# A change to a kernel

A Trainium2 kernel in raw Bass. Each change is traced through the code before it is run; then its result is given, and at the end why.

## The inputs

From the reference program:

~~~python
kernel_name = 'mk_seq_preln_d1_jaxref_r4_29c9e0'
_drawn_inputs = setup_inputs
def setup_inputs(seed: int=0):
    np.random.seed(seed)
    _w = jnp.asarray
    def _L0_attn_setup():
        import jax, jax.numpy as jnp
        import numpy as np
        NUM_HEADS = 16
        def _l2_normalize_complex(z):
            n = jnp.sqrt(jnp.sum(jnp.abs(z) ** 2, axis=-1, keepdims=True))
            return z / n
        key = jax.random.key(seed)
        k1, k2, k3, k4 = jax.random.split(key, 4)
        B, S, D = (4, 1024, 512)
        scale = 1.0 / np.sqrt(D)
        return {'x': jax.random.normal(k1, (B, S, D), dtype=jnp.float32), 'W_q': jax.random.normal(k2, (D, D), dtype=jnp.float32) * scale, 'W_kv': jax.random.normal(k3, (D, D), dtype=jnp.float32) * scale, 'W_o': jax.random.normal(k4, (D, D), dtype=jnp.float32) * scale}
    _L0_attn_in = _L0_attn_setup()
    def _L0_ffn_setup():
        import jax, jax.numpy as jnp
        import numpy as np
        B, S, H, I = (1, 64, 512, 1536)
        def _quantized_matmul(x, w, scale):
            wq = w.astype(jnp.float8_e4m3fn).astype(x.dtype)
            y = jnp.einsum('bsi,io->bso', x, wq)
            return y * scale
        key = jax.random.key(seed)
        ks = jax.random.split(key, 7)
        return {'x': jax.random.normal(ks[0], (B, S, H), dtype=jnp.float32), 'gate_w': jax.random.normal(ks[1], (H, I), dtype=jnp.float32) * 0.02, 'up_w': jax.random.normal(ks[2], (H, I), dtype=jnp.float32) * 0.02, 'down_w': jax.random.normal(ks[3], (I, H), dtype=jnp.float32) * 0.02, 'gate_scale': jax.random.uniform(ks[4], (I,), dtype=jnp.float32, minval=0.5, maxval=1.5), 'up_scale': jax.random.uniform(ks[5], (I,), dtype=jnp.float32, minval=0.5, maxval=1.5), 'down_scale': jax.random.uniform(ks[6], (H,), dtype=jnp.float32, minval=0.5, maxval=1.5)}
    _L0_ffn_in = _L0_ffn_setup()
    _d = {'L0_attn_x': _L0_attn_in['x'], 'L0_attn_W_q': _L0_attn_in['W_q'], 'L0_attn_W_kv': _L0_attn_in['W_kv'], 'L0_attn_W_o': _L0_attn_in['W_o'], 'L0_ffn_gate_w': _L0_ffn_in['gate_w'], 'L0_ffn_up_w': _L0_ffn_in['up_w'], 'L0_ffn_down_w': _L0_ffn_in['down_w'], 'L0_ffn_gate_scale': _L0_ffn_in['gate_scale'], 'L0_ffn_up_scale': _L0_ffn_in['up_scale'], 'L0_ffn_down_scale': _L0_ffn_in['down_scale']}
    _x0 = _d['L0_attn_x']
    _d['L0_attn_x'] = jax.random.normal(jax.random.fold_in(jax.random.key(seed), 1), (4, 512, 512), dtype=_x0.dtype)
    del _x0
    return _d
def setup_inputs(seed=0):
    import zlib
    import numpy as np
    out = dict(_drawn_inputs(seed))
    spreads = {}
    factors = {}
    for name, (base, spread) in spreads.items():
        noise = np.random.default_rng([zlib.crc32(name.encode()), seed]).standard_normal(out[name].shape)
        drawn = base * np.exp(spread * noise) if base else spread * noise
        out[name] = jnp.asarray(drawn.astype(out[name].dtype))
    for name, factor in factors.items():
        out[name] = (out[name] * factor).astype(out[name].dtype)
    return out
~~~

## The kernel

This version passes the check below. Parts that the changes do not touch are left out, as marked.

~~~python
import numpy as np
import concourse.bass as bass
from concourse import mybir
from contextlib import ExitStack
F32 = mybir.dt.float32
F32R = mybir.dt.float32r
F16 = mybir.dt.float16
BF16 = mybir.dt.bfloat16
U16 = mybir.dt.uint16
ALU = mybir.AluOpType
ACT = mybir.ActivationFunctionType
AX = mybir.AxisListType
P = 128
NB = 4
NT = 4
KT = 4
D = 512
NI = 12
NH = 16
HD = 32
EPS = 1e-5
def constants():
# ... lines 23 to 30 left out
    fwd = np.zeros((P, 2, 64))
    inv = np.zeros((P, 2, 2, P))
    for h in range(4):
        r = slice(HD * h, HD * h + HD)
        fwd[r, 0, 16 * h:16 * h + 16] = fre
        fwd[r, 1, 16 * h:16 * h + 16] = fim
# ... lines 37 to 43 left out
    return (np.concatenate([fwd.reshape(P, -1), ident], 1).astype(np.float32),
            np.concatenate([inv.reshape(P, -1), tri, ones], 1).astype(np.float32))
class Line:
    def __init__(self, sem):
        self.sem, self.n, self.q = sem, 0, []
    def do(self, fn, *after, mark=True):
        self.q.append((fn, after, mark))
        if mark:
            self.n += 1
        return (self.sem, self.n)
    def run(self, eng):
        for fn, after, mark in self.q:
            for sem, value in after:
                eng.wait_ge(sem, value)
            ins = fn(eng)
            if mark:
                ins.then_inc(self.sem, 1)
def build(nc, x, xT, w_q, w_kv, woT, gate_w, up_w, down_w, gs_d, us_d, ds_d, cst_d, cst2_d, out):
    ctx = ExitStack()
    with ctx:
        def sb(name, shape, dt):
            return ctx.enter_context(nc.sbuf_tensor(name, shape, dt))
        def sem(name):
            return ctx.enter_context(nc.semaphore(name))
        cst = sb("cst", [P, 256], F32)
        gu = sb("gu", [P, 3, 8, 512], F16)
        dw = sb("dw", [P, NI, 512], F32R)
        wf = sb("wf", [P, 2, 2, KT, 512], F32R)
        wo = sb("wo", [P, 2, KT, 512], F32R)
        xTr = sb("xTr", [P, 2, 512], F32)
        xTs = sb("xTs", [P, 2, KT, 512], F32R)
        qk = sb("qk", [P, NT, 2, 512], F32)
        ks = sb("ks", [P, 2, NT, 512], F16)
        tu = sb("tu", [P, 2, 512], F32)
        pT = sb("pT", [P, 2, 512], F32R)
        h = sb("h", [P, 2, NT, 512], F32)
        hT = sb("hT", [P, 2, 2, KT, 512], F16)
        fu = sb("fu", [P, 2, 2, 512], F32R)
        sl = sb("sl", [P, 2, 512], F32)
        ff = sb("ff", [P, 2, 512], F32)
        ds = sb("ds", [P, 512], F32)
# ... lines 85 to 91 stand in the diff
        S = sb("S", [P, NT, 32], F32)
        E, Q, y0, ya, yy = (sb(n, [P, NT, 33], F32) for n in ("E", "Q", "y0", "ya", "yy"))
        rv = sb("rv", [P, NT], F32)
        sc = sb("sc", [P, NT, 32], F32)
        E2 = sb("E2", [P, 5, NT], F32)
        wst = sb("wst", [P, 8, 6], F32)
        wmv = sb("wmv", [P, 8, 2], F32)
        fwd = cst[:, 0:128].rearrange("p (a c) -> p a c", a=2)
        ident = cst[:, 128:256]
        cst2 = sl[:, :, :].rearrange("p a n -> p (a n)")[:, 0:768]
        inv = cst2[:, 0:512].rearrange("p (a c) -> p a c", a=4)
        stage = hT[:, 1, :, :, :].rearrange("p a k n -> p (a k n)").bitcast(F32).rearrange("p (s n) -> p s n", s=4)
        raw = [hT[:, 0, :, :, :].rearrange("p a k n -> p (a k n)").bitcast(F32).rearrange("p (s n) -> p s n", s=4),
               gu[:, 1, :, :].rearrange("p k n -> p (k n)").bitcast(F32).rearrange("p (s n) -> p s n", s=4)]
        woR = gu[:, 2, :, :].rearrange("p k n -> p (k n)").bitcast(F32).rearrange("p (s n) -> p s n", s=4)
        def bank(name):
            return ctx.enter_context(nc.psum_tensor(name, [P, 512], F32))
        bd = [bank(f"bd{i}") for i in range(NT)]
        bg, bu = bank("bg"), bank("bu")
        ba = [bank("ba0"), bank("ba1")] + [bg, bu] + bd
        pe, act, dve, pool = (Line(sem(n)) for n in ("s_pe", "s_act", "s_dve", "s_pool"))
        sp = Line(sem("s_sp"))
        sent = {}
        def dma(dst, src, name, *after):
            if name not in sent:
                sent[name] = [sem("d_" + name), 0]
            s = sent[name]
            s[1] += 16
            sp.do(lambda e: e.dma_start(dst, src).then_inc(s[0], 16), *after, mark=False)
            return (s[0], s[1])
        a_free = [[] for _ in ba]
        a_next, a_banks = [0], [8]
        def a_bank():
            i = a_next[0] % a_banks[0]
            a_next[0] += 1
            return i
        xtr_free = [[], []]
        xts_read = []
        t_xts = {}
        t_xtr = {}
        def load_xT(b, k):
            slot = k % 2
            src = xT[P * k:P * k + P, D * b:D * b + D]
            if b == 0:
# ... lines 136 to 145 stand in the diff
                xtr_free[k % 2] = [hi, lo]
            t_xts[b, k] = lo
        t_x = {}
        h_free = [[], []]
        t_mv1 = {}
        mv1_read = []
        def load_x(b):
            for t in range(NT):
                after = h_free[b % 2][t] if h_free[b % 2] else ()
                t_x[b, t] = dma(h[:, b % 2, t, :], x[D * b + P * t:D * b + P * t + P, :], f"x{b % 2}{t}", *after)
        def stats1(b, t):
            st = dve.do(lambda e: e.bn_stats(bst[:, t, :], h[:, b % 2, t, :]), t_x[b, t])
            t_mv1[b, t] = dve.do(lambda e: e.bn_aggr(mv1[:, t, :], bst[:, t, :]), st)
# ... lines 159 to 196 stand in the diff
            b = dve.do(lambda e: e.tensor_tensor(a_ap, a_ap, e_ap, ALU.mult), a)
# ... lines 198 to 211 stand in the diff
                t_sc[b, t] = m
        t_qn = {}
        t_ks = {}
        ks_free = {}
        def head_scale(t, w):
# ... lines 217 to 234 stand in the diff
                    first, last = s == 0 and part == 0, s == t and part == 1
                    c = pe.do(lambda e, s=s, part=part, first=first, last=last: e.matmul(
                        ba[i][:, :], tr16[:, 0 if s == t else 1, :], ks[:, part, s, :], start=first, stop=last),
                        *(([*a_free[i]] + [t_ks[b, t], t_tr16]) if first else []), mark=last)
# ... lines 239 to 255 stand in the diff
        pT_next, pT_bufs = [0], [3]
        pT_at = {}
        t_pT = {}
        def pt_piece(b, t):
            i = a_bank()
            for j in range(KT):
                tp = pe.do(lambda e, j=j: e.transpose(ba[i][:, P * j:P * j + P], qk[:, t, 0, P * j:P * j + P], ident),
                           *([*a_free[i], t_p[b, t]] if j == 0 else []), mark=j == KT - 1)
            qk_free[t, 0] = [tp]
            n = pT_next[0] % pT_bufs[0]
            pT_next[0] += 1
            pT_at[b, t] = n
            dst = pTs[n]
            hi = act.do(lambda e: e.activation(dst[:, 0, :], ba[i][:, :], ACT.Copy), tp, *pT_free[n])
            lo = dve.do(lambda e: e.tensor_tensor(dst[:, 1, :], ba[i][:, :], dst[:, 0, :].bitcast(F32), ALU.subtract), hi)
            a_free[i] = [lo]
            t_pT[b, t] = lo
        t_h = {}
        t_mv2 = {}
        def o_piece(b, t):
            i = a_bank()
            first = True
            src = pTs[pT_at[b, t]]
            for j in range(KT):
                for part_p, part_w in ((0, 0), (0, 1), (1, 0)):
                    last = j == KT - 1 and part_p == 1
                    o = pe.do(lambda e, j=j, part_p=part_p, part_w=part_w, first=first, last=last: e.matmul(
                        ba[i][:, :], src[:, part_p, P * j:P * j + P], wo[:, part_w, j, :], start=first, stop=last),
                        *(([*a_free[i], t_pT[b, t]] + t_wo) if first else []), mark=last)
                    first = False
            pT_free[pT_at[b, t]] = [o]
            hh = h[:, b % 2, t, :]
            t_h[b, t] = dve.do(lambda e: e.tensor_tensor(hh, ba[i][:, :], hh, ALU.add), o, t_x[b, t])
            a_free[i] = [t_h[b, t]]
# ... lines 290 to 299 stand in the diff
        hT_free = [[], []]
        t_hn = {}
        def hn_piece(b, t):
            hn = qk[:, t, 1, :]
            t_hn[b, t] = dve.do(lambda e: e.tensor_scalar(hn, h[:, b % 2, t, :], mv2[:, t, 0:1], E2[:, 4, t:t + 1],
                                                          ALU.subtract, ALU.mult), t_r2[b, t], t_ks[b, t])
        def ht_piece(b, t):
            i = a_bank()
            for k in range(KT):
                tp = pe.do(lambda e, k=k: e.transpose(ba[i][:, P * k:P * k + P], qk[:, t, 1, P * k:P * k + P], ident),
                           *([*a_free[i], t_hn[b, t]] if k == 0 else []), mark=k == KT - 1)
            qk_free[t, 1] = [tp]
            src = ba[i][:, :].rearrange("p (k n) -> p k n", k=KT)
            hi_ap = hT[:, b % 2, 0, :, P * t:P * t + P]
            lo_ap = hT[:, b % 2, 1, :, P * t:P * t + P]
            hi = act.do(lambda e: e.activation(hi_ap, src, ACT.Copy), tp, *hT_free[b % 2])
            lo = dve.do(lambda e: e.tensor_tensor(lo_ap, src, hi_ap, ALU.subtract), hi)
            a_free[i] = [lo]
            t_hT[b, t] = lo
        t_silu = {}
        t_f = {}
        ff_free = [[], []]
        ff_next = [0]
        pending = []
        g_free, u_free = [], []
        fu_free = [[], []]
        t_fu = {}
        def gu_piece(b, i):
            nonlocal g_free, u_free
            c, col = i // 4, P * (i % 4)
            n = b * NI + i
            for w, bk, free in ((0, bg, g_free), (1, bu, u_free)):
                for k in range(KT):
                    for part in range(2):
                        first, last = k == 0 and part == 0, k == KT - 1 and part == 1
                        m = pe.do(lambda e, w=w, bk=bk, k=k, part=part, first=first, last=last: e.matmul(
                            bk[:, :], gu[:, c, 4 * w + k, col:col + P], hT[:, b % 2, part, k, :], start=first, stop=last),
                            *((free + [t_hT[b, t] for t in range(NT)] + t_gu[c]) if first else []), mark=last)
                if w == 0:
                    tg = m
                else:
# ... lines 341 to 346 left out
            f = ff[:, r, :]
# ... lines 348 to 350 left out
            t_f[n] = dve.do(lambda e: e.scalar_tensor_tensor(out=f, in0=bu[:, :], scalar=us[:, i:i + 1], in1=s,
                                                             op0=ALU.mult, op1=ALU.mult), tu_, si, *ff_free[r])
            u_free = [t_f[n]]
            pending.append((n, r, f))
        def split_f():
            n, r, f = pending.pop()
            hi = act.do(lambda e: e.activation(fu[:, n % 2, 0, :], f, ACT.Copy), t_f[n], *fu_free[n % 2])
            lo = dve.do(lambda e: e.tensor_tensor(fu[:, n % 2, 1, :], f, fu[:, n % 2, 0, :].bitcast(F32), ALU.subtract), hi)
            ff_free[r] = [hi, lo]
            t_fu[n] = lo
        d_free = [[] for _ in range(NT)]
        t_d = {}
        def d_piece(b, i):
            n = b * NI + i
            for t in range(NT):
                for part in range(2):
                    t_d[t] = pe.do(lambda e, t=t, part=part: e.matmul(
                        bd[t][:, :], fu[:, n % 2, part, P * t:P * t + P], dw[:, i, :],
                        start=i == 0 and part == 0, stop=i == NI - 1 and part == 1),
                        *((([t_fu[n]] + t_dw[i]) if t == 0 else []) + (d_free[t] if i == 0 else []) if part == 0 else []),
                        mark=part == 1)
            fu_free[n % 2] = [t_d[NT - 1]]
        def fin_piece(b):
            freed = []
            for t in range(NT):
                r = ff_next[0] % 2
                ff_next[0] += 1
                y = ff[:, r, :]
                hh = h[:, b % 2, t, :]
                m = dve.do(lambda e, t=t, y=y: e.tensor_tensor(y, bd[t][:, :], ds[:, :], ALU.mult), t_d[t], t_sc_load, *ff_free[r])
                d_free[t] = [m]
                on = dve if b == NB - 1 else pool
                a = on.do(lambda e, y=y, hh=hh: e.tensor_tensor(hh, y, hh, ALU.add), m)
                ff_free[r] = [a]
                freed.append([dma(out[D * b + P * t:D * b + P * t + P, :], hh, f"o{b % 2}{t}", a)])
            h_free[b % 2] = freed
        chunks = []
        for c in range(3):
            for w, src in ((0, gate_w), (1, up_w)):
                for k in range(KT):
                    chunks.append((src[P * k:P * k + P, 512 * c:512 * c + 512], gu[:, c, 4 * w + k, :], c, None))
            for i in range(4 * c, 4 * c + 4):
                chunks.append((down_w[P * i:P * i + P, :], dw[:, i, :], c, i))
        t_gu = {c: [] for c in range(3)}
# ... lines 395 to 423 stand in the diff
                else:
                    t_dw[i] = [b]
                if n + 4 < len(chunks):
# ... lines 427 to 443 stand in the diff
        t_woR = dma(woR, woT.rearrange("(f p) n -> p f n", p=P), "woR")
        load_xT(1, 0)
        load_xT(1, 1)
# ... lines 447 to 477 stand in the diff
                part, half = j // 2, j % 2
                i = a_bank()
                for par in range(2):
                    m = pe.do(lambda e, i=i, par=par, part=part, half=half: e.matmul(
                        ba[i][:, :], inv[:, 2 * par + part, :], woR[:, 2 * half + par, :], start=par == 0, stop=par == 1),
                        *(a_free[i] + [t_woR, t_cst2] if par == 0 else []), mark=par == 1)
                hi = act.do(lambda e, i=i, j=j: e.activation(wo[:, 0, j, :], ba[i][:, :], ACT.Copy), m)
                lo = dve.do(lambda e, i=i, j=j: e.tensor_tensor(wo[:, 1, j, :], ba[i][:, :],
                                                                wo[:, 0, j, :].bitcast(F32), ALU.subtract), hi)
# ... lines 487 to 554 stand in the diff
            if 6 <= slot <= 9:
# ... lines 556 to 561 stand in the diff
            if slot == 11:
                ht_piece(b, 3)
        def behind_d(b, slot):
            if slot == 1:
# ... lines 566 to 581 stand in the diff
                    hn_piece(b, t)
            if slot == 10:
                ht_piece(b, 2)
# ... lines 585 to 595 stand in the diff
                    fin_piece(b - 1)
                    if b + 1 < NB:
                        load_x(b + 1)
                if b + 2 < NB:
                    if i == 4:
                        load_xT(b + 2, 0)
                        load_xT(b + 2, 1)
                    if 6 <= i < 10:
# ... lines 604 to 612 stand in the diff
            if name[0] == "o":
                sp.do(lambda e: e.nop(), (s[0], s[1]), mark=False)
        with nc.Block() as block:
            @block.sync
            def _(e):
                sp.run(e)
            @block.tensor
            def _(e):
                pe.run(e)
            @block.scalar
            def _(e):
                act.run(e)
            @block.vector
            def _(e):
                dve.run(e)
            @block.gpsimd
            def _(e):
                pool.run(e)
def kernel(L0_attn_x, L0_attn_W_q, L0_attn_W_kv, L0_attn_W_o, L0_ffn_gate_w, L0_ffn_up_w, L0_ffn_down_w,
           L0_ffn_gate_scale, L0_ffn_up_scale, L0_ffn_down_scale):
    import concourse.bacc as bacc
    from concourse.bass_utils import run_bass_kernel_spmd
    x = np.ascontiguousarray(np.asarray(L0_attn_x).reshape(NB * D, D))
    cst, cst2 = constants()
    arrays = {
        "x": x,
        "xT": np.ascontiguousarray(x.T),
        "w_q": np.ascontiguousarray(L0_attn_W_q),
        "w_kv": np.ascontiguousarray(L0_attn_W_kv),
        "woT": np.ascontiguousarray(np.asarray(L0_attn_W_o).T),
        "gate_w": np.ascontiguousarray(L0_ffn_gate_w),
        "up_w": np.ascontiguousarray(L0_ffn_up_w),
        "down_w": np.ascontiguousarray(L0_ffn_down_w),
        "gs": np.ascontiguousarray(np.asarray(L0_ffn_gate_scale).reshape(NI, P).T),
        "us": np.ascontiguousarray(np.asarray(L0_ffn_up_scale).reshape(NI, P).T),
        "ds": np.ascontiguousarray(L0_ffn_down_scale),
        "cst": cst,
        "cst2": cst2,
    }
    nc = bacc.Bacc("TRN2", target_bir_lowering=False, num_devices=1)
    args = [nc.dram_tensor(n + "_dram", a.shape, mybir.dt.from_np(a.dtype), kind="ExternalInput").ap()
            for n, a in arrays.items()]
    out = nc.dram_tensor("out_dram", (NB * D, D), F32, kind="ExternalOutput").ap()
    build(nc, *args, out)
    r = run_bass_kernel_spmd(nc, [{n + "_dram": a for n, a in arrays.items()}], core_ids=[0])
    return r.results[0]["out_dram"].reshape(NB, D, D)
~~~

## The check

Each version is built for the chip and then run in the instruction-level simulator with its race detector on. The run must end, and the outputs must be finite and agree with the reference within bounds. A version can fail by a data race, a semaphore race, a deadlock, NaN or inf, wrong values, a read of memory that it has not written, or a refusal by the build. The simulator fills memory that was never written with NaN and refuses most reads of bytes that still belong to an earlier tile.

## Change 1, to the kernel above

~~~diff
--- before.py
+++ after.py
@@ -85,7 +85,7 @@
         gs = sb("gs", [P, NI], F32)
         us = sb("us", [P, NI], F32)
         tr16 = sb("tr16", [P, 2, P], F16)
-        mq = sb("mq", [P, 2, 512], BF16)
+        mq = sb("mq", [P, 3, 512], BF16)
         bst = sb("bst", [P, 8, 6], F32)
         mv1 = sb("mv1", [P, NT, 2], F32)
         mv2 = sb("mv2", [P, NT, 2], F32)
@@ -136,10 +136,10 @@
                 t_xtr[b, k] = dma(h[:, 1, k, :], src, f"x1{k}")
             else:
                 t_xtr[b, k] = dma(xTr[:, slot, :], src, f"xtr{slot}", *xtr_free[slot])
-        def split_xT(b, k):
+        def split_xT(b, k, on=pool):
             src = h[:, 1, k, :] if b == 0 else xTr[:, k % 2, :]
             hi = act.do(lambda e: e.activation(xTs[:, 0, k, :], src, ACT.Copy), t_xtr[b, k], *xts_read)
-            lo = pool.do(lambda e: e.tensor_tensor(xTs[:, 1, k, :], src, xTs[:, 0, k, :].bitcast(F32), ALU.subtract), hi)
+            lo = on.do(lambda e: e.tensor_tensor(xTs[:, 1, k, :], src, xTs[:, 0, k, :].bitcast(F32), ALU.subtract), hi)
             if b == 0:
                 h_free[1].append([hi, lo])
             else:
@@ -159,38 +159,45 @@
         qk_free = {}
         t_S = {}
         t_qk = {}
-        sq_free = []
+        sq_free = [[], []]
+        t_sq = {}
+        def round_one(b):
+            if b == 0:
+                rnd(pool)
+                expo()
         def qk_piece(b, t):
-            nonlocal sq_free
-            done = []
-            sqs = []
             for w in range(2):
-                i = a_bank()
-                first = True
-                for k in range(KT):
-                    for part_x, part_w in ((0, 0), (0, 1), (1, 0)):
-                        last = k == KT - 1 and part_x == 1
-                        pe_t = pe.do(lambda e, w=w, k=k, part_x=part_x, part_w=part_w, first=first, last=last, i=i: e.matmul(
-                            ba[i][:, :], xTs[:, part_x, k, P * t:P * t + P], wf[:, w, part_w, k, :],
-                            start=first, stop=last),
-                            *(([*a_free[i]] + [t_xts[b, kk] for kk in range(KT)] + t_wf[w]) if first else []), mark=last)
-                        first = False
-                sq = act.do(lambda e, i=i, w=w: e.activation(tu[:, w, :], ba[i][:, :], ACT.Square), pe_t, *sq_free)
-                cp = act.do(lambda e, i=i, w=w: e.activation(qk[:, t, w, :], ba[i][:, :], ACT.Copy),
-                            *qk_free.get((t, w), []))
-                a_free[i] = [cp]
-                sqs.append(sq)
-                done.append(cp)
+                qk_mm(b, t, w)
+                qk_sum(b, t, w)
+                round_one(b - 1)
+        def qk_mm(b, t, w):
+            i = a_bank()
+            first = True
+            for k in range(KT):
+                for part_x, part_w in ((0, 0), (0, 1), (1, 0)):
+                    after = a_free[i] if first else []
+                    if part_x == part_w:
+                        after = after + [t_xts[b, k], t_wf[w, k]]
+                    last = k == KT - 1 and part_x == 1
+                    pe_t = pe.do(lambda e, w=w, k=k, part_x=part_x, part_w=part_w, first=first, last=last, i=i: e.matmul(
+                        ba[i][:, :], xTs[:, part_x, k, P * t:P * t + P], wf[:, w, part_w, k, :],
+                        start=first, stop=last), *after, mark=last)
+                    first = False
+            t_sq[b, t, w] = act.do(lambda e, i=i, w=w: e.activation(tu[:, w, :], ba[i][:, :], ACT.Square), pe_t, *sq_free[w])
+            cp = act.do(lambda e, i=i, w=w: e.activation(qk[:, t, w, :], ba[i][:, :], ACT.Copy),
+                        *qk_free.get((t, w), []))
+            a_free[i] = [cp]
+            t_qk[b, t, w] = cp
             if t == NT - 1:
                 xts_read[:] = [pe_t]
-            for w in range(2):
-                v = tu[:, w, :].rearrange("p (a c j) -> p c a j", a=2, c=NH)
-                red = dve.do(lambda e, w=w, v=v: e.tensor_reduce(S[:, t, NH * w:NH * w + NH], v, AX.XY, ALU.add), sqs[w])
-            sq_free = [red]
+        def qk_sum(b, t, w):
+            v = tu[:, w, :].rearrange("p (a c j) -> p c a j", a=2, c=NH)
+            red = dve.do(lambda e: e.tensor_reduce(S[:, t, NH * w:NH * w + NH], v, AX.XY, ALU.add), t_sq[b, t, w])
+            sq_free[w] = [red]
             t_S[b, t] = red
-            t_qk[b, t] = done
-        def refined_rsqrt(e_ap, q_ap, y_ap, a_ap, out_ap, ready, q_read):
-            sq = act.do(lambda e: e.activation(q_ap, e_ap, ACT.Sqrt), ready, *q_read)
+        def refined_rsqrt(e_ap, q_ap, y_ap, a_ap, out_ap, ready, meanwhile=lambda: None):
+            sq = act.do(lambda e: e.activation(q_ap, e_ap, ACT.Sqrt), ready)
+            meanwhile()
             r = dve.do(lambda e: e.reciprocal(y_ap, q_ap), sq)
             a = dve.do(lambda e: e.scalar_tensor_tensor(out=a_ap, in0=y_ap, scalar=-0.5, in1=y_ap,
                                                         op0=ALU.mult, op1=ALU.mult), r)
@@ -198,14 +205,14 @@
             return dve.do(lambda e: e.scalar_tensor_tensor(out=out_ap, in0=a_ap, scalar=1.5, in1=y_ap,
                                                            op0=ALU.add, op1=ALU.mult), b)
         t_sc = {}
-        def norm_piece(b, ts):
+        def norm_piece(b, ts, meanwhile=lambda: None):
             g = slice(ts[0], ts[-1] + 1)
             n = len(ts)
             ve = dve.do(lambda e: e.tensor_scalar(E[:, g, 0], mv1[:, g, 1], EPS, None, ALU.add), t_mv1[b, ts[-1]])
             r = dve.do(lambda e: e.reciprocal(rv[:, g], E[:, g, 0]), ve)
             ss = dve.do(lambda e: e.tensor_tensor(E[:, g, 1:33], S[:, g, :], rv[:, g].unsqueeze(2).broadcast_to([P, n, 32]),
                                                   ALU.mult), r, t_S[b, ts[-1]])
-            y = refined_rsqrt(E[:, g, :], Q[:, g, :], y0[:, g, :], ya[:, g, :], yy[:, g, :], ss, [])
+            y = refined_rsqrt(E[:, g, :], Q[:, g, :], y0[:, g, :], ya[:, g, :], yy[:, g, :], ss, meanwhile)
             m = dve.do(lambda e: e.tensor_tensor(sc[:, g, :], yy[:, g, 1:33], yy[:, g, 0:1].broadcast_to([P, n, 32]),
                                                  ALU.mult), y)
             for t in ts:
@@ -217,18 +224,21 @@
             return sc[:, t, NH * w:NH * w + NH].unsqueeze(1).unsqueeze(3).broadcast_to([P, 2, NH, 16])
         def split_heads(ap):
             return ap.rearrange("p (a c j) -> p a c j", a=2, c=NH)
-        def scale_piece(b, t):
+        def scale_kv(b, t):
             kn = dve.do(lambda e: e.tensor_tensor(split_heads(qk[:, t, 1, :]), split_heads(qk[:, t, 1, :]),
-                                                  head_scale(t, 1), ALU.mult), t_sc[b, t], t_qk[b, t][1])
+                                                  head_scale(t, 1), ALU.mult), t_sc[b, t], t_qk[b, t, 1])
             hi = act.do(lambda e: e.activation(ks[:, 0, t, :], qk[:, t, 1, :], ACT.Copy), kn, *ks_free.get(t, []))
-            lo = pool.do(lambda e: e.tensor_tensor(ks[:, 1, t, :], qk[:, t, 1, :], ks[:, 0, t, :], ALU.subtract), hi)
-            t_qn[b, t] = dve.do(lambda e: e.tensor_tensor(split_heads(qk[:, t, 0, :]), split_heads(qk[:, t, 0, :]),
-                                                          head_scale(t, 0), ALU.mult), t_qk[b, t][0])
-            t_ks[b, t] = lo
+            t_ks[b, t] = pool.do(lambda e: e.tensor_tensor(ks[:, 1, t, :], qk[:, t, 1, :], ks[:, 0, t, :], ALU.subtract), hi)
+        def scale_q(b, t, on=dve):
+            t_qn[b, t] = on.do(lambda e: e.tensor_tensor(split_heads(qk[:, t, 0, :]), split_heads(qk[:, t, 0, :]),
+                                                         head_scale(t, 0), ALU.mult), t_sc[b, t], t_qk[b, t, 0])
         t_p = {}
-        tu_free = [[]]
+        tu_free = [[], []]
+        t_c = {}
         def tri_piece(b, t):
-            nonlocal sq_free
+            tri_mm(b, t)
+            product(b, t)
+        def tri_mm(b, t):
             i = a_bank()
             for s in range(t + 1):
                 for part in range(2):
@@ -239,17 +249,24 @@
             if t == NT - 1:
                 for s in range(NT):
                     ks_free[s] = [c]
+            t_c[b, t] = (i, c)
+        def product(b, t):
+            i, c = t_c[b, t]
             qn = qk[:, t, 0, :]
-            T, U = tu[:, 0, :], tu[:, 1, :]
-            tt = dve.do(lambda e: e.tensor_tensor(T, qn, ba[i][:, :], ALU.mult), c, t_qn[b, t], *tu_free[0], *sq_free)
+            own = b > 0 or t == 2
+            buf = tu if own else ff
+            T, U = buf[:, 0, :], buf[:, 1, :]
+            tt = dve.do(lambda e: e.tensor_tensor(T, qn, ba[i][:, :], ALU.mult), c, t_qn[b, t],
+                        *tu_free[own], *(sq_free[0] + sq_free[1] if own else []))
             dve.do(lambda e: e.tensor_tensor(U[:, 0:256], qn[:, 0:256], ba[i][:, 256:512], ALU.mult))
             u = dve.do(lambda e: e.tensor_tensor(U[:, 256:512], qn[:, 256:512], ba[i][:, 0:256], ALU.mult))
             a_free[i] = [u]
             r = pool.do(lambda e: e.tensor_tensor(qn[:, 0:256], T[:, 0:256], T[:, 256:512], ALU.subtract), u)
             m = pool.do(lambda e: e.tensor_tensor(qn[:, 256:512], U[:, 0:256], U[:, 256:512], ALU.add))
             z = pool.do(lambda e: e.tensor_copy(split_heads(qn)[:, :, :, 0], split_heads(T)[:, :, :, 0]), r, m)
-            tu_free[0] = [z]
-            sq_free = [z]
+            tu_free[own] = [z]
+            if own:
+                sq_free[:] = [[z], [z]]
             t_p[b, t] = z
         pTs = [pT[:, :, :], fu[:, 0, :, :], fu[:, 1, :, :]]
         pT_free = [[], [], []]
@@ -290,10 +307,10 @@
             st = dve.do(lambda e: e.bn_stats(bst[:, 4 + t, :], hh), t_h[b, t])
             t_mv2[b, t] = dve.do(lambda e: e.bn_aggr(mv2[:, t, :], bst[:, 4 + t, :]), st)
         t_r2 = {}
-        def ln2_piece(b, ts):
+        def ln2_piece(b, ts, meanwhile=lambda: None):
             g = slice(ts[0], ts[-1] + 1)
             ve = dve.do(lambda e: e.tensor_scalar(E2[:, 0, g], mv2[:, g, 1], EPS, None, ALU.add), t_mv2[b, ts[-1]])
-            r = refined_rsqrt(E2[:, 0, g], E2[:, 1, g], E2[:, 2, g], E2[:, 3, g], E2[:, 4, g], ve, [])
+            r = refined_rsqrt(E2[:, 0, g], E2[:, 1, g], E2[:, 2, g], E2[:, 3, g], E2[:, 4, g], ve, meanwhile)
             for t in ts:
                 t_r2[b, t] = r
         t_hT = {}
@@ -395,29 +412,37 @@
         t_dw = {}
         st_free = [[] for _ in range(4)]
         t_st = {}
-        mq_free = [[], []]
+        mq_free = [[], [], []]
         def load_chunk(n):
             t_st[n] = dma(stage[:, n % 4, :], chunks[n][0], f"st{n % 4}", *st_free[n % 4])
-        quant_next = [0]
-        def quant(*on):
-            ns = range(quant_next[0], quant_next[0] + len(on))
-            quant_next[0] += len(on)
-            e1, e2 = {}, {}
-            for n in ns:
+        MQ = 3
+        e_next, r_next = [0], [0]
+        t_e = {}
+        def expo(count=1):
+            for _ in range(count):
+                n = e_next[0]
+                if n == len(chunks):
+                    return
+                assert n < r_next[0] + MQ
+                e_next[0] += 1
+                m = mq[:, n % MQ, :]
                 top = stage[:, n % 4, :].bitcast(U16).rearrange("p (n t) -> p n t", t=2)[:, :, 1]
-                e1[n] = dve.do(lambda e, n=n, top=top: e.tensor_scalar(mq[:, n % 2, :].bitcast(U16), top, 0x7F80, 0x0040,
-                                                                       ALU.bitwise_and, ALU.bitwise_or),
-                               t_st[n], *mq_free[n % 2])
-            for n in ns:
-                e2[n] = dve.do(lambda e, n=n: e.tensor_scalar(mq[:, n % 2, :], mq[:, n % 2, :], 1.5 * 2.0 ** -6, 2.0 ** 20,
-                                                              ALU.max, ALU.mult), e1[n])
-            for n, eng in zip(ns, on):
+                x = dve.do(lambda e, m=m, top=top: e.tensor_scalar(m.bitcast(U16), top, 0x7F80, 0x0040,
+                                                                   ALU.bitwise_and, ALU.bitwise_or),
+                           t_st[n], *mq_free[n % MQ])
+                t_e[n] = dve.do(lambda e, m=m: e.tensor_scalar(m, m, 1.5 * 2.0 ** -6, 2.0 ** 20, ALU.max, ALU.mult), x)
+        def rnd(*on):
+            for eng in on:
+                n = r_next[0]
+                if n == len(chunks):
+                    return
+                r_next[0] += 1
                 _, dst, c, i = chunks[n]
-                w, m = stage[:, n % 4, :], mq[:, n % 2, :]
+                w, m = stage[:, n % 4, :], mq[:, n % MQ, :]
                 after = wo_raw_read if (i is None and c == 2) else raw_read[1] if (i is None and c == 1) else []
-                a = eng.do(lambda e, w=w, m=m: e.tensor_tensor(w, w, m, ALU.add), e2[n])
+                a = eng.do(lambda e, w=w, m=m: e.tensor_tensor(w, w, m, ALU.add), t_e[n])
                 b = eng.do(lambda e, w=w, m=m, dst=dst: e.tensor_tensor(dst, w, m, ALU.subtract), a, *after)
-                mq_free[n % 2] = [b]
+                mq_free[n % MQ] = [b]
                 st_free[n % 4] = [b]
                 if i is None:
                     t_gu[c].append(b)
@@ -427,17 +452,17 @@
                     load_chunk(n + 4)
                 else:
                     hT_free[1].append(b)
-        t_cst = dma(cst[:, :], cst_d, "cst")
-        t_cst2 = dma(cst2, cst2_d, "cst2")
         t_raw = {}
         for w, src in ((0, w_q), (1, w_kv)):
             for f in range(KT):
                 t_raw[w, f] = dma(raw[w][:, f, :], src[P * f:P * f + P, :], f"raw{w}{f}")
             if w == 0:
-                for k in range(KT):
-                    load_xT(0, k)
+                t_cst = dma(cst[:, :], cst_d, "cst")
+        for k in range(KT):
+            load_xT(0, k)
         load_chunk(0)
         load_chunk(1)
+        t_cst2 = dma(cst2, cst2_d, "cst2")
         load_x(0)
         load_chunk(2)
         load_chunk(3)
@@ -447,31 +472,47 @@
         dma(gs[:, :], gs_d, "sc")
         dma(us[:, :], us_d, "sc")
         t_sc_load = dma(ds[:, :], ds_d.rearrange("(a n) -> a n", a=1).broadcast_to([P, D]), "sc")
-        t_tr16 = act.do(lambda e: e.activation(tr16[:, :, :], cst2[:, 512:768].rearrange("p (a n) -> p a n", a=2), ACT.Copy),
-                        t_cst2)
-        t_wf = [[], []]
+        t_wf = {}
         raw_read = [[], []]
         wo_raw_read = []
-        def center(w):
-            js = [(f, KT * w + f) for f in range(KT)]
-            st = [dve.do(lambda e, f=f, j=j: e.bn_stats(wst[:, j, :], raw[w][:, f, :]), t_raw[w, f]) for f, j in js]
-            ag = [dve.do(lambda e, j=j: e.bn_aggr(wmv[:, j, :], wst[:, j, :]), st[f]) for f, j in js]
-            return [dve.do(lambda e, f=f, j=j: e.tensor_scalar(raw[w][:, f, :], raw[w][:, f, :], wmv[:, j, 0:1], None,
-                                                               ALU.subtract), ag[f]) for f, j in js]
+        def center():
+            js = [(w, f, KT * w + f) for w in range(2) for f in range(KT)]
+            st, ag, out = {}, {}, ([], [])
+            for step in range(len(js) + 2):
+                if step < len(js):
+                    w, f, j = js[step]
+                    st[j] = dve.do(lambda e, w=w, f=f, j=j: e.bn_stats(wst[:, j, :], raw[w][:, f, :]), t_raw[w, f])
+                if 1 <= step <= len(js):
+                    j = step - 1
+                    ag[j] = dve.do(lambda e, j=j: e.bn_aggr(wmv[:, j, :], wst[:, j, :]), st[j])
+                if 2 <= step:
+                    w, f, j = js[step - 2]
+                    if w == 0:
+                        ng = dve.do(lambda e, j=j: e.tensor_scalar(wmv[:, j, 1:2], wmv[:, j, 0:1], -1.0, None, ALU.mult), ag[j])
+                        out[w].append(act.do(lambda e, f=f, j=j: e.activation(raw[0][:, f, :], raw[0][:, f, :], ACT.Identity,
+                                                                              bias=wmv[:, j, 1:2]), ng))
+                    else:
+                        out[w].append(dve.do(lambda e, f=f, j=j: e.tensor_scalar(raw[1][:, f, :], raw[1][:, f, :], wmv[:, j, 0:1],
+                                                                                 None, ALU.subtract), ag[j]))
+            return out
         def transform(w, t_c):
-            for k in range(KT):
-                i = a_bank()
-                view = ba[i][:, :].rearrange("p (a n) -> p a n", a=2)
-                for f in range(KT):
-                    m = pe.do(lambda e, f=f, view=view, k=k: e.matmul(view[:, :, 64 * f:64 * f + 64], raw[w][:, f, P * k:P * k + P],
-                                                                     fwd, start=True, stop=True),
-                              *(a_free[i] + [t_cst] if f == 0 else []), *([t_c[f]] if k == 0 else []), mark=f == KT - 1)
-                hi = act.do(lambda e, i=i, k=k: e.activation(wf[:, w, 0, k, :], ba[i][:, :], ACT.Copy), m)
+            at = [a_bank() for _ in range(KT)]
+            done = {}
+            for f in range(KT):
+                for k, i in enumerate(at):
+                    view = ba[i][:, :].rearrange("p (a n) -> p a n", a=2)
+                    done[k] = pe.do(lambda e, f=f, view=view, k=k: e.matmul(
+                        view[:, :, 64 * f:64 * f + 64], raw[w][:, f, P * k:P * k + P], fwd, start=True, stop=True),
+                        *(a_free[i] + [t_cst] if f == 0 else []), *([t_c[f]] if k == 0 else []), mark=f == KT - 1)
+            raw_read[w] = [done[KT - 1]]
+            return at, done
+        def split_wf(w, at, done):
+            for k, i in enumerate(at):
+                hi = act.do(lambda e, i=i, k=k: e.activation(wf[:, w, 0, k, :], ba[i][:, :], ACT.Copy), done[k])
                 lo = dve.do(lambda e, i=i, k=k: e.tensor_tensor(wf[:, w, 1, k, :], ba[i][:, :],
                                                                 wf[:, w, 0, k, :].bitcast(F32), ALU.subtract), hi)
                 a_free[i] = [lo]
-                t_wf[w] = [lo]
-                raw_read[w] = [m]
+                t_wf[w, k] = lo
         t_wo = []
         def transform_o():
             for j in range(KT):
@@ -487,68 +528,111 @@
                 a_free[i] = [lo]
                 t_wo[:] = [lo]
                 wo_raw_read[:] = [m]
-        for k in range(KT):
-            split_xT(0, k)
-        t_c = [center(0), center(1)]
-        transform(0, t_c[0])
-        quant(pool, pool)
-        transform(1, t_c[1])
+        one = dve.do(lambda e: e.memset(Q[:, 0, 0:1], 1.0))
+        act.do(lambda e: e.activation(Q[:, 0, 1:2], Q[:, 0, 0:1], ACT.Sqrt), one)
+        t_c0, t_c1 = center()
+        wf0 = transform(0, t_c0)
+        split_xT(0, 0)
+        split_xT(0, 1)
+        split_xT(0, 2, dve)
+        split_xT(0, 3, dve)
+        split_wf(0, *wf0)
+        wf1 = transform(1, t_c1)
+        expo(2)
+        split_wf(1, *wf1)
         hT_free[0] = raw_read[0]
-        quant(pool, pool)
+        rnd(pool)
+        expo()
+        rnd(pool)
+        qk_mm(0, 0, 0)
+        qk_mm(0, 0, 1)
+        qk_sum(0, 0, 0)
+        qk_sum(0, 0, 1)
+        t_tr16 = act.do(lambda e: e.activation(tr16[:, :, :], cst2[:, 512:768].rearrange("p (a n) -> p a n", a=2), ACT.Copy),
+                        t_cst2)
+        qk_mm(0, 1, 0)
+        qk_mm(0, 1, 1)
         for t in range(NT):
             stats1(0, t)
-        quant(pool, pool)
-        qk_piece(0, 0)
-        qk_piece(0, 1)
-        norm_piece(0, [0, 1])
-        scale_piece(0, 0)
-        scale_piece(0, 1)
-        qk_piece(0, 2)
-        qk_piece(0, 3)
-        norm_piece(0, [2, 3])
-        tri_piece(0, 0)
-        tri_piece(0, 1)
-        quant(pool, pool)
-        scale_piece(0, 2)
-        scale_piece(0, 3)
-        transform_o()
-        load_x(1)
+        expo(2)
+        rnd(pool, pool)
+        qk_sum(0, 1, 0)
+        qk_sum(0, 1, 1)
+        norm_piece(0, [0, 1], lambda: expo(2))
+        rnd(pool, pool)
+        qk_mm(0, 2, 0)
+        qk_mm(0, 2, 1)
+        scale_kv(0, 0)
+        scale_kv(0, 1)
+        qk_mm(0, 3, 0)
+        qk_mm(0, 3, 1)
+        scale_q(0, 0)
+        scale_q(0, 1)
+        qk_sum(0, 2, 0)
+        qk_sum(0, 2, 1)
+        expo(1)
+        qk_sum(0, 3, 0)
+        qk_sum(0, 3, 1)
         split_xT(1, 0)
         split_xT(1, 1)
-        pt_piece(0, 0)
-        pt_piece(0, 1)
-        tri_piece(0, 2)
-        o_piece(0, 0)
-        tri_piece(0, 3)
-        o_piece(0, 1)
-        quant(pool, pool)
         load_xT(1, 2)
         load_xT(1, 3)
-        ln2_piece(0, [0, 1])
+        tri_mm(0, 0)
+        tri_mm(0, 1)
+        norm_piece(0, [2, 3], lambda: product(0, 0))
+        scale_kv(0, 2)
+        scale_kv(0, 3)
+        product(0, 1)
+        scale_q(0, 2)
+        scale_q(0, 3)
+        load_x(1)
+        transform_o()
+        pt_piece(0, 0)
+        tri_mm(0, 2)
+        product(0, 2)
+        pt_piece(0, 1)
+        tri_mm(0, 3)
+        product(0, 3)
+        o_piece(0, 0)
         pt_piece(0, 2)
+        o_piece(0, 1)
+        pt_piece(0, 3)
+        ln2_piece(0, [0, 1], lambda: expo(1))
+        split_xT(1, 2)
+        split_xT(1, 3)
         hn_piece(0, 0)
         hn_piece(0, 1)
+        rnd(pool, pool)
         o_piece(0, 2)
-        pt_piece(0, 3)
+        o_piece(0, 3)
+        ln2_piece(0, [2, 3], lambda: expo(1))
+        hn_piece(0, 2)
+        hn_piece(0, 3)
         ht_piece(0, 0)
         ht_piece(0, 1)
-        o_piece(0, 3)
-        split_xT(1, 2)
-        split_xT(1, 3)
-        ln2_piece(0, [2, 3])
-        hn_piece(0, 2)
-        hn_piece(0, 3)
+        rnd(pool)
+        qk_mm(1, 0, 0)
         ht_piece(0, 2)
         ht_piece(0, 3)
-        quant(pool, pool)
+        qk_mm(1, 0, 1)
+        expo()
+        rnd(pool)
+        qk_sum(1, 0, 0)
+        expo()
+        rnd(pool)
+        qk_sum(1, 0, 1)
+        expo()
+        rnd(pool)
+        expo()
         a_banks[0] = 2
         pT_bufs[0] = 1
         fu_free[:] = pT_free[1:]
         g_free, u_free = a_free[2], a_free[3]
         for t in range(NT):
             d_free[t] = a_free[4 + t]
+            ff_free[t % 2] = tu_free[0]
         def before_d(b, slot):
-            if slot in (0, 1):
+            if slot in (0, 1) and (b, slot) != (1, 0):
                 qk_piece(b, slot)
             if slot == 2:
                 qk_piece(b, 3)
@@ -556,6 +640,8 @@
                 o_piece(b, slot - 6)
             if 5 <= slot <= 8:
                 pt_piece(b, slot - 5)
+            if 5 <= slot <= 7:
+                tri_piece(b, slot - 4)
             if slot == 10:
                 ht_piece(b, 0)
                 ht_piece(b, 1)
@@ -566,16 +652,19 @@
                 qk_piece(b, 2)
                 for t in range(NT):
                     stats1(b, t)
-            if slot == 2:
-                norm_piece(b, range(NT))
+                    if t == 1:
+                        round_one(b - 1)
             if slot == 3:
-                scale_piece(b, 0)
-                scale_piece(b, 1)
+                norm_piece(b, range(NT), split_f)
+                scale_kv(b, 0)
+                scale_q(b, 0)
+                for t in range(1, NT):
+                    scale_kv(b, t)
             if slot == 4:
-                scale_piece(b, 2)
-                scale_piece(b, 3)
-            if 4 <= slot <= 7:
-                tri_piece(b, slot - 4)
+                tri_piece(b, 0)
+                split_f()
+                for t in range(1, NT):
+                    scale_q(b, t)
             if slot == 9:
                 ln2_piece(b, range(NT))
                 for t in range(NT):
@@ -585,11 +674,16 @@
         for b in range(NB):
             for i in range(NI):
                 gu_piece(b, i)
+                if i < 4:
+                    round_one(b)
                 if b + 1 < NB:
                     before_d(b + 1, i)
                 if (b, i) != (0, 0):
                     d_piece(*divmod(b * NI + i - 1, NI))
-                split_f()
+                if i not in (3, 4) or b == NB - 1:
+                    split_f()
+                if i != 3:
+                    round_one(b)
                 if b + 1 < NB:
                     behind_d(b + 1, i)
                 if i == 0 and b > 0:
@@ -604,9 +698,8 @@
                         split_xT(b + 2, i - 6)
                         if i < 8:
                             load_xT(b + 2, i - 4)
-                if b == 0 and i < 8:
-                    quant(pool, dve)
-                    quant(pool if i % 2 else dve)
+                if i > 2:
+                    round_one(b)
         d_piece(NB - 1, NI - 1)
         fin_piece(NB - 1)
         for name, s in sent.items():
~~~

### Trace

1. The diff, hunk by hunk.
 - `mq` goes from 2 to 3 slots of [512] BF16.
 - `split_xT` takes an engine for its low part.
 - `qk_piece` is cut into `qk_mm` (PE banks, `tu[:, w, :]`, `qk`) and `qk_sum` (`S`). `sq_free` becomes one list per `w`. `refined_rsqrt` takes a `meanwhile` callback.
 - `norm_piece` passes `meanwhile` on. `scale_piece` becomes `scale_kv` and `scale_q`. `tri_piece` becomes `tri_mm` and `product`, which uses `ff` for b = 0 except t = 2, and `tu` otherwise.
 - `ln2_piece` passes `meanwhile` on. `quant` becomes `expo` and `rnd` with counters.
 - The DMA order of cst, cst2 and xT moves. `center` is pipelined and `transform` is split from `split_wf`.
 - The prologue is reordered. The loop slots for `tri_piece`, `scale_*`, `split_f` and `round_one` move.

2. Space. `mq` grows by 1024 bytes.
 - 1024 (cst) + 24576 (gu) + 24576 (dw) + 32768 (wf) + 16384 (wo) + 4096 (xTr) + 16384 (xTs) + 16384 (qk) + 8192 (ks) + 4096 (tu) + 4096 (pT) + 16384 (h) + 16384 (hT) + 8192 (fu) + 4096 (sl) + 4096 (ff) + 2048 (ds) = 203776.
 - gs and us 96, tr16 512, mq 3072, bst 192, mv1 and mv2 64, S 512, the five [4, 33] tiles 2640, rv 16, sc 512, E2 80, wst 192, wmv 64 bring it to 211728.
 - The Trainium skill's SBUF page gives about 208 KiB usable, 212992 bytes. It fits, with about 1,100 to spare for small padding.

3. `expo`/`rnd` counters, as (e, r). There are 3 * (8 + 4) = 36 chunks.
 - `expo(2)` gives (2, 0). `rnd`, `expo`, `rnd` give (3, 2). `expo(2)` asserts 3 < 5 and 4 < 5, giving (5, 2). `rnd(pool, pool)` gives (5, 4).
 - The first `norm_piece` gives (7, 4), then (7, 6). `expo(1)` gives (8, 6). The first `ln2_piece` tests 8 < 9, giving (9, 6), then (9, 8). The second gives (10, 8), then (10, 9).
 - The tail `expo`, `rnd` pairs end at (14, 12). No assert fires, and every `rnd` finds `t_e[n]`.
 - In the loop with b = 0, r reaches 21 after i = 1, 25 after i = 2, 27 after i = 3, 29 after i = 4, 35 after i = 7 and 36 in i = 8.
 - `gu_piece(0, 0)` needs chunks 0 to 7, `gu_piece(0, 4)` needs up to 19, and `gu_piece(0, 8)` needs up to 31. All are already listed.
 - `ht_piece(1, 0)` at slot 10 overwrites the `stage` bytes with `*hT_free[1]`. The last four rounds have been appended by then.

4. `mq` slots: does `expo` of chunk n see the free list of chunk n - 3? The assert `n < r_next[0] + MQ` forces `rnd` of n - 3 to have been called. `mq_free[n % MQ] = [b]` then holds its tick, so this closes.

5. `center` on ACT uses `bias=wmv[:, j, 1:2]`. DVE writes that column with `ng`, after `ag[j]`, and ACT waits on `ng`. An SBUF [P, 1] bias is legal. `transform` lists `t_c[f]` at k = 0 of each f, and PE then reads that f for k = 1 to 3 in its own order.

6. `transform` and the banks. `at` takes banks 0 to 3 for w = 0 and 4 to 7 for w = 1. `split_wf` stores `t_wf[w, k]` before any `qk_mm` reads it. `qk_mm` takes bank 0 for (0, 0, 0) up to bank 7 for (0, 3, 1), each waiting on the `lo` that emptied it. `if part_x == part_w` waits for each k's `t_xts` and `t_wf` at its first matmul. This closes.

7. `ff` as product scratch. Products t = 0, 1 and 3 chain through `tu_free[0]`. `ff_free[t % 2] = tu_free[0]` then hands the last `z` to the first `scalar_tensor_tensor` on `ff`. This closes. For t = 2, `tt` waits on `sq_free[0] + sq_free[1]`, which by then are the reductions of t = 3.

8. `tu` between Square and reduction: does every Square wait for the reduction that last read its half? The wait is `*sq_free[w]`, expanded when `qk_mm` is called, and only `qk_sum` (or an own `product`) renews it.
 - `qk_mm(0, 0, w)` finds empty lists, then `qk_sum(0, 0, w)` is called.
 - `qk_mm(0, 1, w)` waits for reductions (0, 0, w), then `qk_sum(0, 1, w)` is called.
 - `qk_mm(0, 2, w)` waits for reductions (0, 1, w).
 - The next calls are `scale_kv(0, 0)`, `scale_kv(0, 1)`, `qk_mm(0, 3, 0)`, `qk_mm(0, 3, 1)`, `scale_q(0, 0)`, `scale_q(0, 1)`, and only then `qk_sum(0, 2, 0)`.
 - When `qk_mm(0, 3, 0)` is called, `sq_free[0]` therefore still holds reduction (0, 1, 0). Its Square overwrites `tu[:, 0, :]` without a listed wait for reduction (0, 2, 0).

9. Does some other wait supply that order?
 - ACT queue: Square and Copy of (0, 2, 0), Square and Copy of (0, 2, 1), `hi` of `scale_kv(0, 0)`, `hi` of `scale_kv(0, 1)`, Square (0, 3, 0).
 - The `hi` lines wait on `kn`, so the newest DVE tick that ACT has seen is `kn` of (0, 1).
 - DVE queue after that `kn`: `scale_q(0, 0)`, `scale_q(0, 1)`, reduction (0, 2, 0). The reduction lies three ticks later.
 - The remaining wait is `pe_t`. PE waits for `a_free[6]`, the `lo` of `split_wf(1)`, plus `t_xts` and `t_wf`, all older. None reaches reduction (0, 2, 0).
 - The reduction waits only on `t_sq[0, 2, 0]`, an earlier ACT tick.
 - So the ACT write of `tu[:, 0, :]` and the DVE read of the same 2 KiB are unordered. The w = 1 half has the same gap: Square (0, 3, 1) waits for reduction (0, 1, 1), while reduction (0, 2, 1) comes later.
 - The engines are independent and synchronise only through semaphores, as the Trainium skill's architecture page says. No queue order covers an ACT and DVE pair.

10. Could the gap be harmless? If ACT arrives first, `S[:, 2, :]` receives the sums of squares of tile 3, and both head scales of tile 2 become wrong. If DVE arrives first, the values are right. Nothing in the code fixes which, and the race detector sees the unordered pair either way.

11. Remaining places. `qk_mm(1, 0, 0)` and `qk_mm(1, 0, 1)` precede their sums, but `sq_free` is `[z]` of `product(0, 2)` and each half is written once before its `qk_sum`. `qk_piece` alternates the two calls per w. `split_f` is skipped at i = 3 and 4, yet `norm_piece(b, range(NT), split_f)` and the slot-4 call run it before the next `d_piece`. No wait on an unissued tick shows, so no deadlock.

12. Weighing. The sole fault is the one of steps 8 and 9, present in the wait graph on every schedule. Wrong sums in `S[:, 2, :]` are possible on some timings only. No refusal or hang was found ahead of it. The forecast is a data race on `tu`, between Square (0, 3, w) on ACT and reduction (0, 2, w) on DVE.

Verdict before the run: it fails with a data race (chance of passing: 5 in 100).

### Result

The version failed with a data race.

~~~text
RaceCondition: Single-core race (core 0)
WRITE(tu) without proper synchronization with prior op READ(tu) which is DVE instruction #74, but this WRITE is only synchronized with DVE instructions through #71.
Prior Instruction I-4958 : DVE TensorReduce wait:S[s_act]>=28 out=[dt.float32@S_set+64:[[128, 128], [1, 16]]] in=[dt.float32@tu_set:[[1024, 128], [16, 16], [256, 2], [1, 16]]] op=AluOpType.add axis=AxisListType.XY  update:S[s_dve]++1
Current Instruction I-4132 : ACT Activation wait:S[s_dve]>=56 out=[dt.float32@tu_set:[[1024, 128], [1, 512]]] in=[dt.float32@bd2_set:[[512, 128], [1, 512]], 0, 1, 0] func=ActivationFunctionType.Square  update:S[s_act]++1
~~~

## Trying a fix

Steps 8 and 9 found it. `S_set+64` is `S[:, 2, 0:16]`, so #74 is reduction (0, 2, 0). The Square reading `bd2` is (0, 3, 0); its listed wait `s_dve>=56` is older, and #71, three ticks short, fits `kn` of (0, 1).

~~~diff
--- before.py
+++ after.py
@@ -565,10 +565,10 @@
         scale_kv(0, 0)
         scale_kv(0, 1)
+        qk_sum(0, 2, 0)
+        qk_sum(0, 2, 1)
         qk_mm(0, 3, 0)
         qk_mm(0, 3, 1)
         scale_q(0, 0)
         scale_q(0, 1)
-        qk_sum(0, 2, 0)
-        qk_sum(0, 2, 1)
         expo(1)
         qk_sum(0, 3, 0)
~~~

Both reductions of tile 2 now renew `sq_free[w]` before `qk_mm(0, 3, w)` expands it, so both halves of `tu` are covered. Each reduction waits only on a Square already queued, so no cycle arises. No bank, slot or byte count changes, and the split calls stay. What remains is a second fault hidden behind the first, in the reordered prologue or loop; a recount of banks, `ff`, `pT` and `mq` found none. Chance of passing: 88 in 100.

The patched version passed the check.

The run confirms that the race is gone, and the check finds no second fault behind it; the patched version was not run on a chip. The patch cures the fault. It makes Square (0, 3, w) wait for reduction (0, 2, w), as a single buffer per w requires, and in the DVE queue `scale_q(0, 0)` and `scale_q(0, 1)` now stand behind both reductions of tile 2. The split calls stay, and no other printed place needs mending.

## Why change 1 failed

The rule comes from the code: `*sq_free[w]` is expanded when `qk_mm` is called, so a Square waits for the reductions queued by then and for no later one. In the first kernel `qk_piece` queued both reductions of a tile and set `sq_free = [red]` before the Squares of the next tile.

A chip is exposed too: the Trainium skill's architecture page says engines synchronise only through semaphores, so an early Square could spoil `S[:, 2, :]`. Which engine arrives first on a chip was not run.

The trace in hindsight. The forecast was right, and steps 8 and 9 decided it. The space total of 211728 bytes, the counters through (14, 12) and the rounds 21, 25, 27, 29, 35 and 36 recount as written. The failing run names only the w = 0 pair; the w = 1 pair follows from the same lines. The "no deadlock" of step 11 was not tested by that run, which stopped at the race. The patched version ran to its end, which bears it out for the patched order.

To carry over. When a piece that fills and drains a scratch buffer is split in two, and the waits are taken from a Python list at call time, check for each buffer half that the call queuing the last read comes before the call queuing the next overwrite, and that the waits of the overwrite reach that read.
